# A change to a kernel

A Trainium2 kernel in raw Bass. Each change is traced through the code before it is run; then its result is given, and at the end why.

## The inputs

From the reference program:

~~~python
kernel_name = 'mk_gnn_resnorm_d4_gnn_r8_3fb17f'
~~~

The reference program's inputs, by name, type and shape:

~~~text
x: float32 [6250, 64]
src: int32 [206250]
dst: int32 [206250]
edge_attr_64: float32 [206250, 64]
L0_gnn_M_W: float32 [64, 128]
L0_gnn_M_b: float32 [64]
L0_gnn_U_W: float32 [64, 128]
L0_gnn_U_b: float32 [64]
L1_gnn_W1: float32 [64, 32]
L1_gnn_b1: float32 [32]
L1_gnn_W2: float32 [32, 64]
L1_gnn_b2: float32 [64]
L2_gnn_W_node: float32 [64, 64]
L2_gnn_W_edge: float32 [64, 64]
L2_gnn_attn_query: float32 [4, 16]
L2_gnn_attn_key: float32 [4, 16]
L2_gnn_attn_edge: float32 [4, 16]
L2_gnn_bias: float32 [64]
L3_gnn_W1: float32 [64, 64]
L3_gnn_b1: float32 [64]
L3_gnn_gamma1: float32 [64]
L3_gnn_beta1: float32 [64]
L3_gnn_W2: float32 [64, 64]
L3_gnn_b2: float32 [64]
L3_gnn_gamma2: float32 [64]
L3_gnn_beta2: float32 [64]
~~~

## The kernel

This version passes the check below. Parts that the changes do not touch are left out, as marked.

~~~python
import concourse.bass as bass
from concourse import mybir
from contextlib import ExitStack
F32 = mybir.dt.float32
BF16 = mybir.dt.bfloat16
F8 = mybir.dt.float8e4
I32 = mybir.dt.int32
ALU = mybir.AluOpType
ACT = mybir.ActivationFunctionType
AX = mybir.AxisListType.X
P = 125
D = 64
HEADS = 4
HD = D // HEADS
BIG = 1.0e30
GROUP = 3
BANK = 512
U = 22
BUFS = 3
PAIRS = U // 2
EPS = 1e-5
WIN = 5
WIN_EDGES = 256
WINS = P // WIN
MAX_COUNT = 15
ABUFS = 5
HIST_CHUNKS = 24
FLAG_AT = 0.5
HC = 23
AW = HD + 1
ROW2 = HEADS * AW
def gnn_kernel(nc, a, out):
    N, E = a["x"].shape[0], a["src"].shape[0]
    B, J = N // P, E // P
    CHUNKS = J // U
    ITER = CHUNKS // BUFS
    ABLOCKS = CHUNKS - HIST_CHUNKS
    assert ABLOCKS >= B and HIST_CHUNKS % BUFS == 0 and HIST_CHUNKS * 3 * HC >= J and WINS * WIN == P
    assert B * P == N and J * P == E and CHUNKS * U == J and ITER * BUFS == CHUNKS
    ctx = ExitStack()
    with ctx:
        def sb(name, shape, dt=F32):
            return ctx.enter_context(nc.sbuf_tensor(name, shape, dt))
        sems = {}
        def S(name):
            if name not in sems:
                sems[name] = ctx.enter_context(nc.semaphore(name))
            return sems[name]
        def dram(name, shape):
            return nc.dram_tensor(name, shape, F32, kind="Internal").ap()
        adjacency = nc.dram_tensor("adjacency", [ABLOCKS, P, B * P // 2], BF16, kind="Internal").ap()
        records = dram("records", [E + WIN_EDGES, 2])
        start_node = nc.dram_tensor("start_node", [N, 1], I32, kind="Internal").ap()
# ... lines 54 to 60 left out
        big = sb("big", [P, J * HEADS])
        spare = sb("spare", [128, N])
        cross_sel = spare[0:P, :]
        X = sb("X", [P, B, D])
# ... lines 65 to 77 left out
        ident = sb("ident", [128, 128])
        ones = sb("ones", [P, P])
        tri = sb("tri", [P, P])
        iotaP = sb("iotaP", [P, P], BF16)
        iotaB = sb("iotaB", [P, B], BF16)
# ... lines 83 to 85 left out
        WG = sb("WG", [128, 128])
        WE = sb("WE", [128, 2 * (D + HEADS)])
        WU = sb("WU", [128, D])
        WN = sb("WN", [128, 2 * (D + 2 * HEADS)])
# ... lines 90 to 95 left out
        bias = sb("bias", [P, 11, D])
# ... lines 97 to 112 left out
        rec_all = sb("rec_all", [128, BUFS * WINS * 4])
        rec = [rec_all[:, k * WINS * 4:(k + 1) * WINS * 4].rearrange("p (w c v) -> p w c v", w=WINS, c=2) for k in range(BUFS)]
        key = sb("key", [128, WINS, 2])
        checks = sb("checks", [P, 8])
        flagI = sb("flagI", [P, 1], I32)
        rs_in = sb("rs_in", [P, D])
        rs_out = sb("rs_out", [P, D])
# ... lines 120 to 126 left out
        bmax = sb("bmax", [P, 3, HEADS])
        xe = [big[:, k * U * D:(k + 1) * U * D] for k in range(BUFS)]
        o = BUFS * U * D
        hotP = big[:, o:o + (HC * P + 1) // 2].bitcast(BF16)[:, 0:HC * P].rearrange("p (j n) -> p j n", j=HC)
        o += (HC * P + 1) // 2
        hotB = big[:, o:o + HC * B // 2].bitcast(BF16).rearrange("p (j n) -> p j n", j=HC)
        assert o + HC * B // 2 <= J * HEADS and HC * B % 2 == 0
        XZ = big[:, 0:B * 2 * D].rearrange("p (b f) -> p b f", b=B)
        query = big[:, :].rearrange("p (j h) -> p j h", h=HEADS)
        dstI = Zflat[:, 0:J].bitcast(I32)
        JH = HIST_CHUNKS * 3 * HC
        dstF = Zflat[:, JH:JH + J]
        node_half = Zflat[:, 0:JH].bitcast(BF16)
        pnode, bnode = node_half[:, 0:JH], node_half[:, JH:2 * JH]
# ... lines 141 to 143 left out
        ablock_space = [spare[0:P, n * AB4:(n + 1) * AB4] for n in range(BUFS)]
        ablock = [t.bitcast(F8)[:, 0:B * P].rearrange("p (b d) -> p b d", b=B) for t in ablock_space]
        junk = tmpf[:, 0:AB4].bitcast(F8)[:, 0:B * P].rearrange("p (b d) -> p b d", b=B)
        WK = WIN * B + P
# ... lines 148 to 151 left out
        def pairs_of_bytes(t):
            return t.bitcast(BF16)[:, 0:B * P // 2]
        def parts3(w):
            return big[:, 0:B * 3 * w // 2].bitcast(BF16).rearrange("p (b t f) -> p b t f", b=B, t=3)
        ps = ctx.enter_context(nc.psum_tensor("ps", [128, 8, BANK], F32))
        def v3(t, w, n=B):
            return t[:, 0:n * w].rearrange("p (b f) -> p b f", b=n)
        def chunk3(t, w):
            return t[:, 0:U * w].rearrange("p (j f) -> p j f", j=U)
        def run3(t, w):
            return t[:, 0:w * (U + 1)].rearrange("p (f j) -> p f j", f=w)
        def rowsof(r, i, k):
            v = sums[r].rearrange("(p j) f -> p j f", p=P)
            return v[:, bass.ds(i * (BUFS * U) + k * U, U), :]
        PASSW = (D, 32, 32, ROW2, D, D)
        GCN_NO = {1: 0, 2: 1, 4: 2, 5: 3}
        def seq(r):
            return GCN_NO[r] if r in GCN_NO else r // 3
        def PS(name, r):
            return S(name + "_gcn") if r in GCN_NO else S(name)
        CORRW = (D, 32, 32, ROW2 + HEADS + 1, D, D)
        def units(src, kind):
            if kind == "pair":
                return [src[:, 2 * u:2 * u + 2, :].rearrange("p b f -> p (b f)") for u in range(B // 2)]
            return [src[:, u, :] for u in range(B)]
        T64, T32, T72 = v3(Tflat, D), v3(Tflat, 32), v3(Tflat, D + 2 * HEADS)
        tmp64 = v3(tmpf, D)
        LINEARS = {
# ... lines 180 to 187 left out
        ORDER = list(LINEARS)
# ... lines 189 to 192 left out
        def groups(name):
            us = LINEARS[name][0]
            return [us[i:i + GROUP] for i in range(0, len(us), GROUP)]
        BIASES = ("L0_gnn_M_b", "L0_gnn_U_b", "L1_gnn_b1", "L1_gnn_b2", "L2_gnn_bias", "L3_gnn_b1", "L3_gnn_gamma1",
                  "L3_gnn_beta1", "L3_gnn_b2", "L3_gnn_gamma2", "L3_gnn_beta2")
        W_LOADS = 18 + 4 + len(BIASES)
        HALVES = (range(0, 6), range(6, PAIRS))
        SIDE = ((0, 1, 2), (range(0, 8), range(8, 16), range(16, WINS)))
        PAIRS_W = (WINS + 1) // 2
        def pair_bank(p):
            return 7 if p == PAIRS_W - 1 else 4 + p % 3
        block = ctx.enter_context(nc.Block())
        @block.sync
        def _(sp):
            dense = [None]
            def load(dst, src, sem="loaded"):
                sp.dma_start(dst, src).then_inc(S(sem), 16)
# ... lines 210 to 244 left out
            def store_table(r, src):
                sp.wait_ge(PS("table_ready", r), seq(r) + 1)
                sp.dma_start(tables[r].rearrange("(b p) f -> p b f", p=P), src).then_inc(PS("table", r), 16)
            def gcn_loads(r, src):
                with sp.If(dense[0] == 1):
                    sp.wait_ge(S("parts_ready"), seq(r) + 1)
                    with sp.Fori(0, B // ABUFS) as i:
                        for k in range(ABUFS):
                            sp.wait_ge(S("a_used"), i * ABUFS + (seq(r) * B + k + 1))
                            sp.dma_start(pairs_of_bytes(abuf_space[k]),
                                         adjacency[bass.ds(i * ABUFS + k, 1), :, :].rearrange("a p n -> (a p) n")).then_inc(S(f"a{k}"), 16)
                with sp.Else():
                    store_table(r, src)
            store_table(0, T64)
            edges = a["edge_attr_64"].rearrange("(p j) f -> p j f", p=P)
            def load_edges(i, k):
                sp.wait_ge(S("xt_turned"), (i * BUFS + k) * 2 + 2)
                sp.dma_start(chunk3(xe[k], D), edges[:, bass.ds(i * (BUFS * U) + k * U, U), :]).then_inc(S(f"xe{k}"), 16)
            with sp.Fori(0, HIST_CHUNKS // BUFS) as i:
                for k in range(BUFS):
                    load_edges(i, k)
            sp.wait_ge(S("starts_ready"), 1)
            sp.dma_start(start_node.rearrange("(b p) a -> p b a", p=P), startnI[:, :].unsqueeze(2), allow_slow_non_contiguous=True).then_inc(S("starts_put"), 16)
            sp.wait_ge(S("starts_put"), 16)
            sp.dma_start(starts[:, 0:N // WIN].unsqueeze(2), start_node.rearrange("(w d) a -> a w d", d=WIN)[:, :, 0:1],
                         allow_slow_non_contiguous=True).then_inc(S("starts_back"), 16)
            sp.wait_ge(S("starts_back"), 16)
            with sp.Fori(HIST_CHUNKS // BUFS, ITER) as i:
                for k in range(BUFS):
                    load_edges(i, k)
                    sp.wait_ge(S("rec_used"), i * BUFS + (k + 1 - HIST_CHUNKS))
                    for w in range(WINS):
                        at = (i * BUFS - (HIST_CHUNKS - k)) * WINS + w
                        first = sp.value_load(starts[0:1, bass.ds(at, 1)], min_val=0, max_val=E)
                        sp.dma_start(rec[k][:, w, :, :].rearrange("p c v -> p (c v)"),
                                     records[bass.ds(first, WIN_EDGES), :].rearrange("(p c) v -> p (c v)", c=2)).then_inc(S(f"rec{k}"), 16)
            sp.wait_ge(S("flag_ready"), 1)
            dense[0] = sp.value_load(flagI[0:1, 0:1], min_val=0, max_val=1)
            gcn_loads(1, T32)
            gcn_loads(2, T32)
            sp.wait_ge(S("table_ready"), 2)
            sp.dma_start(tables[3].rearrange("(b p) f -> p b f", p=P), T72[:, :, 0:ROW2]).then_inc(S("table"), 16)
            sp.dma_start(query_table.rearrange("(b p) f -> p b f", p=P), T72[:, :, ROW2:ROW2 + HEADS]).then_inc(S("query_table"), 16)
            sp.dma_start(query_start[0:E, :].rearrange("(p j) h -> p (j h)", p=P), big[:, :]).then_inc(S("query_zero"), 16)
            sp.wait_ge(S("query_put"), 16 * B)
            sp.dma_start(big[:, :], query_start[0:E, :].rearrange("(p j) h -> p (j h)", p=P)).then_inc(S("query_back"), 16)
            gcn_loads(4, T64)
            gcn_loads(5, T64)
# ... lines 293 to 315 left out
            def gather(dst, table, index, sem):
                g.indirect_dma_start(out=dst, out_offset=None, in_=table,
                                     in_offset=bass.IndirectOffsetOnAxis(ap=index, axis=0)).then_inc(sem, 16)
            def edge_pass(r):
                w = PASSW[r]
                r0 = seq(r) * CHUNKS
                g.wait_ge(PS("table", r), 16 * (seq(r) + 1))
                with g.Fori(0, ITER) as i:
                    for k in range(BUFS):
                        g.wait_ge(PS("idx_ready", r), i * BUFS + (r0 + k + 1))
                        g.sem_inc(S("gather_begun"), 1)
                        for j in range(U):
                            gather(chunk3(gath[k], w)[:, j, :], tables[r], idx[k][:, j:j + 1], PS(f"gathered{k}", r))
            def node_gather(r):
                w = sums[r].shape[1]
                g.wait_ge(PS("stored", r), 16 * (CHUNKS * (seq(r) + 1) + 1))
                g.wait_ge(S("ends_ready"), 1)
                g.wait_ge(PS("z_free", r), seq(r) + 1)
                for b in range(B):
                    gather(v3(Zflat, w)[:, b, :], sums[r], endI[:, b:b + 1], PS("nodes_gathered", r))
# ... lines 336 to 357 left out
        def _(pe):
            def linear(name):
                _, w, ncol = LINEARS[name]
                gs, base = groups(name), group_base[name]
                pe.wait_ge(S("in_" + name), 1)
                def turn(n):
                    q = base + n
                    if q >= 2:
                        pe.wait_ge(S("lin_copied"), q - 1)
                    for i, u in enumerate(gs[n]):
                        last = pe.transpose(ps[:, q % 2, i * P:(i + 1) * P], u, ident[0:P, 0:P])
                    last.then_inc(S("lin_turned"), 1)
                turn(0)
                for n in range(len(gs)):
                    if n + 1 < len(gs):
                        turn(n + 1)
                    q = base + n
                    pe.wait_ge(S("lin_copied"), q + 1)
                    if q >= 2:
                        pe.wait_ge(S("lin_taken"), q - 1)
                    for i in range(len(gs[n])):
                        last = pe.matmul(ps[0:P, 2 + q % 2, i * ncol:(i + 1) * ncol], lin_in[q % 2][:, i, :], w[:, 0:ncol],
                                         start=True, stop=True)
                    last.then_inc(S("lin_done"), 1)
            def crossing(r, rhs):
                w = CORRW[r]
                per = min(8, BANK // w)
                pe.wait_ge(PS("cross_in", r), seq(r) + 1)
                for b in range(B):
                    last = pe.matmul(ps[0:P, b // per, (b % per) * w:(b % per + 1) * w], cross_sel[:, b * P:(b + 1) * P], rhs,
                                     start=True, stop=True)
                last.then_inc(PS("cross_out", r), 1)
            def gcn_products(r, rhs):
                w = PASSW[r]
                with pe.If(dense == 1):
                    pe.wait_ge(S("parts_ready"), seq(r) + 1)
                    with pe.Fori(0, B // ABUFS) as i:
                        for k in range(ABUFS):
# ... lines 396 to 398 left out
                            for b in range(B):
                                last = pe.matmul(ps[0:P, k, 0:3 * w], abuf[k][:, b, :],
                                                 parts3(w)[:, b, :, :].rearrange("p t f -> p (t f)"), start=(b == 0), stop=(b == B - 1))
                            last.then_inc(S("a_used"), 1)
                with pe.Else():
                    crossing(r, rhs)
            def column_sums(n):
                pe.wait_ge(S("colsum_in"), n + 1)
                pe.matmul(ps[0:P, 7, 0:D], ones[:, :], nt[:, 0, :], start=True, stop=True).then_inc(S("colsum_out"), 1)
            pe.wait_ge(S("loaded_w"), 16 * W_LOADS)
            pe.wait_ge(S("pool_const"), 13)
            pe.transpose(ps[:, 0, 0:128], srcG[:, :], ident[:, :])
            pe.transpose(ps[:, 1, 0:128], srcE[:, :], ident[:, :])
            pe.transpose(ps[:, 2, 0:D], srcU[:, :], ident[0:D, 0:D]).then_inc(S("w_turned"), 1)
            linear("message")
            pe.wait_ge(S("hist_zero"), 1)
            pe.matmul(ps[0:P, 7, 0:B], hotP[:, 0, :], hotB[:, 0, :], start=True, stop=False, skip_group_check=True).then_inc(S("hot_used"), 1)
            pe.sem_inc(S("xt_turned"), 2 * BUFS)
            pe.sem_inc(S("a_used"), ABUFS)
            def turn_edges(i, k, h):
                q = (i * BUFS + k) * 2 + h
                if h == 0:
                    pe.wait_ge(S(f"xe{k}"), i * 16 + 16)
                pe.wait_ge(S("xt_copied"), q + 1)
                for u in HALVES[h]:
                    v = u - HALVES[h][0]
                    last = pe.transpose(ps[:, v // 4, (v % 4) * P:(v % 4 + 1) * P], xe[k][:, u * 2 * D:(u + 1) * 2 * D], ident[0:P, 0:P])
                last.then_inc(S("xt_turned"), 1)
            def edge_products(i, k, h):
                q = (i * BUFS + k) * 2 + h
                pe.wait_ge(S("xt_copied"), q + 2)
                pe.wait_ge(S("edge_taken"), q + 1)
                for u in HALVES[h]:
                    v = u - HALVES[h][0]
                    last = pe.matmul(ps[0:P, 2 + v // 3, (v % 3) * 136:(v % 3 + 1) * 136], xT[:, u, :], WE[:, :], start=True, stop=True)
                last.then_inc(S("edge_done"), 1)
            def hist(i, k, part):
                n = (i * BUFS + k) * 3 + part
                pe.wait_ge(S("hot_ready"), n + 1)
                for j in range(HC):
                    last = pe.matmul(ps[0:P, 7, 0:B], hotP[:, j, :], hotB[:, j, :], start=False, stop=False, skip_group_check=True)
                last.then_inc(S("hot_used"), 1)
            def windows(i, k, ws):
                for w in ws:
                    at = (i * BUFS - (HIST_CHUNKS - k)) * WINS + w
                    pair = (i * BUFS - (HIST_CHUNKS - k)) * PAIRS_W + w // 2
                    pe.wait_ge(S("winhot"), at + 1)
                    if w % 2 == 0:
                        pe.wait_ge(S("win_copied"), pair + 1)
                    bank = pair_bank(w // 2)
                    hb = winhot[w % 4]
                    for c in range(2):
                        last = pe.matmul(ps[0:P, bank, WIN * B * (w % 2):WIN * B * (w % 2 + 1)],
                                         hb[:, 2 * WIN * B + c * P:2 * WIN * B + (c + 1) * P],
                                         hb[:, c * WIN * B:(c + 1) * WIN * B], start=(c == 0), stop=(c == 1))
                    last.then_inc(S("win_done"), 1)
            for lo, hi, side in ((0, HIST_CHUNKS // BUFS, hist), (HIST_CHUNKS // BUFS, ITER, windows)):
                with pe.Fori(lo, hi) as i:
                    for k in range(BUFS):
                        turn_edges(i, k, 0)
                        side(i, k, SIDE[side is windows][0])
                        edge_products(i, k, 0)
                        turn_edges(i, k, 1)
                        side(i, k, SIDE[side is windows][1])
                        edge_products(i, k, 1)
                        side(i, k, SIDE[side is windows][2])
                if side is hist:
                    pe.wait_ge(S("cum_in"), 1)
                    pe.matmul(ps[0:P, 7, 64:64 + B], tri_incl[:, :], deg[:, :], start=True, stop=True)
                    pe.matmul(ps[0:P, 7, 128:128 + B], ones[:, :], deg[:, :], start=True, stop=True).then_inc(S("cum_out"), 1)
                    pe.wait_ge(S("cum_in"), 2)
                    pe.matmul(ps[0:P, 7, 192:192 + B], shift4[:, :], cum[:, :], start=True, stop=True).then_inc(S("cum_out"), 1)
            pe.wait_ge(S("checks_in"), 1)
            pe.matmul(ps[0:P, 7, 256:257], ones[:, :], checks[:, 0:1], start=True, stop=True).then_inc(S("checks_out"), 1)
            pe.wait_ge(S("flag_ready"), 1)
            dense = pe.value_load(flagI[0:1, 0:1], min_val=0, max_val=1)
            crossing(0, chunk3(rows, D)[:, U - 1, :])
# ... lines 476 to 496 left out
        def _(act):
            def linear(name):
                base = group_base[name]
                for n, us in enumerate(groups(name)):
                    q = base + n
                    act.wait_ge(S("lin_turned"), q + 1)
                    if q >= 2:
                        act.wait_ge(S("lin_done"), q - 1)
                    w = len(us)
                    act.copy(lin_in[q % 2][:, 0:w, :], ps[:, q % 2, 0:w * P].rearrange("p (u n) -> p u n", u=w)).then_inc(S("lin_copied"), 1)
            root_n = [0]
            def root(w=B):
                root_n[0] += 1
                act.wait_ge(S("root_in"), root_n[0])
                act.activation(rs_out[:, 0:w], rs_in[:, 0:w], ACT.Sqrt).then_inc(S("root_out"), 1)
            def expand(r, c, w):
                act.wait_ge(PS("keepc_ready", r), c + (seq(r) * CHUNKS + 1))
                act.copy(run3(factor, w)[:, :, 1:U + 1],
                         keepc[:, :].unsqueeze(1).to_broadcast([P, w, U])).then_inc(PS("factor_ready", r), 1)
            def store_rows(r, i, k, w):
                c = i * BUFS + k
                c1 = c + (seq(r) * CHUNKS + 1)
                act.wait_ge(PS("scanned", r), c1)
                act.wait_ge(PS("stored", r), c1 * 16)
                full = sums[r].shape[1]
                v = chunk3(rows, full)
                if full > w:
                    act.copy(v[:, :, w:full], mrun[:, :, 1:U + 1].rearrange("p h j -> p j h")).then_inc(S("rows_max"), 1)
                    act.wait_ge(S("rows_max"), c + 1)
                act.copy(v[:, :, 0:w], run3(runs, w)[:, :, 1:U + 1].rearrange("p f j -> p j f")).then_inc(PS("rows_ready", r), 1)
                act.wait_ge(PS("rows_ready", r), c + (seq(r) * CHUNKS + 2))
                act.dma_start(rowsof(r, i, k), v).then_inc(PS("stored", r), 16)
# ... lines 529 to 533 left out
            act.sem_inc(S("win_copied"), 3)
            act.sem_inc(S("xt_copied"), 1)
            linear("message")
            def copy_turned(i, k, h):
                q = (i * BUFS + k) * 2 + h
                act.wait_ge(S("xt_turned"), q + (2 * BUFS + 1))
                act.wait_ge(S("edge_done"), q + 1)
                n, at = len(HALVES[h]), HALVES[h][0]
                act.copy(xT[:, at:at + 4, :], ps[:, 0, 0:4 * P].rearrange("p (u n) -> p u n", n=P))
                act.copy(xT[:, at + 4:at + n, :], ps[:, 1, 0:(n - 4) * P].rearrange("p (u n) -> p u n", n=P)).then_inc(S("xt_copied"), 1)
            def relu(i, k):
                v = run3(values, D)[:, :, 1:U + 1]
                act.wait_ge(S("edge_taken"), (i * BUFS + k) * 2 + 3)
                act.activation(v, v, ACT.Relu).then_inc(S("messages_ready"), 1)
            def copy_windows(i, k, pairs):
                at = (i * BUFS - (HIST_CHUNKS - k)) * WINS
                if 0 in pairs:
                    act.wait_ge(S(f"block_stored{k}"), (i - (HIST_CHUNKS // BUFS - 1)) * 16)
                for p in pairs:
                    n = min(2, WINS - 2 * p)
                    act.wait_ge(S("win_done"), at + (2 * p + n + 4))
                    act.sem_inc(S("copy_begun"), 1)
                    act.copy(ablock[k][:, :, 2 * p * WIN:(2 * p + n) * WIN].rearrange("p b (w d) -> p w d b", w=n),
                             ps[0:P, pair_bank(p), 0:n * WIN * B].rearrange("p (w d b) -> p w d b", w=n, d=WIN),
                             saturate=False).then_inc(S("win_copied"), 1)
            def finish_block(i, k):
                n = i * BUFS - (HIST_CHUNKS - k)
                act.wait_ge(S("win_copied"), n * PAIRS_W + (PAIRS_W + 3))
                act.wait_ge(S("carried"), n + (HIST_CHUNKS - BUFS + 1))
                act.sem_inc(S("copy_begun"), 1)
                act.activation(junk, ablock[k], ACT.Relu, bias=checks[:, 7:8], accum_out=checks[:, 1 + k:2 + k],
                               saturate=False).then_inc(S("checked"), 1)
                act.dma_start(adjacency[bass.ds(n, 1), :, :].rearrange("a p n -> (a p) n"),
                              pairs_of_bytes(ablock_space[k])).then_inc(S(f"block_stored{k}"), 16)
            with act.Fori(0, HIST_CHUNKS // BUFS) as i:
                for k in range(BUFS):
                    expand(0, i * BUFS + k, D)
                    copy_turned(i, k, 0)
                    copy_turned(i, k, 1)
                    relu(i, k)
                    store_rows(0, i, k, D)
            root()
            with act.Fori(HIST_CHUNKS // BUFS, ITER) as i:
                for k in range(BUFS):
                    expand(0, i * BUFS + k, D)
                    copy_turned(i, k, 0)
                    copy_windows(i, k, range(0, 4))
                    copy_turned(i, k, 1)
                    copy_windows(i, k, range(4, 8))
                    relu(i, k)
                    copy_windows(i, k, range(8, PAIRS_W))
                    finish_block(i, k)
                    store_rows(0, i, k, D)
            act.wait_ge(S("flag_ready"), 1)
            dense = act.value_load(flagI[0:1, 0:1], min_val=0, max_val=1)
# ... lines 589 to 626 left out
        def _(dve):
            done = [0]
            def do(ins):
                done[0] += 1
                ins.then_inc(S("dve"), 1)
                dve.wait_ge(S("dve"), done[0])
            def tell(name, n=1):
                dve.sem_inc(S(name), n)
            TT, TS, STT, CP = dve.tensor_tensor, dve.tensor_scalar, dve.scalar_tensor_tensor, dve.tensor_copy
            def over(t, w):
                return t.unsqueeze(2).to_broadcast([P, t.shape[1], w])
            def row(t, n):
                return t.unsqueeze(1).to_broadcast([P, n, t.shape[1]])
# ... lines 640 to 642 left out
            tell("zeroed")
            do(dve.memset(keep[:, 0:1], 0.0))
            do(dve.memset(factor[:, :], 0.0))
            do(dve.memset(hotP, 0.0))
            do(dve.memset(hotB, 0.0))
            tell("hist_zero")
            dve.wait_ge(S("loaded_idx"), 64)
            do(CP(srcI[:, J:J + BUFS * U], srcI[:, 0:BUFS * U]))
# ... lines 651 to 654 left out
            def divide(t, quotient, remainder):
                do(TS(qI, t, 1.0 / P, -0.496, ALU.mult, ALU.add))
                do(CP(q, qI))
                do(STT(rest, q, -float(P), t, ALU.mult, ALU.add))
                do(TS(off, rest, 0.0, None, ALU.is_lt))
                do(TT(q, q, off, ALU.subtract))
                do(STT(rest, off, float(P), rest, ALU.mult, ALU.add))
                do(TS(off, rest, float(P), None, ALU.is_ge))
                do(TT(quotient, q, off, ALU.add))
                do(STT(remainder, off, -float(P), rest, ALU.mult, ALU.add))
# ... lines 665 to 692 left out
            def take(name, n, us, ins):
                dve.wait_ge(S("lin_done"), group_base[name] + n + 1)
                ins(n, us).then_inc(S("lin_taken"), 1)
                dve.wait_ge(S("lin_taken"), group_base[name] + n + 1)
            def product(name, op):
                ncol = LINEARS[name][2]
                per = 2 if len(LINEARS[name][0]) < B else 1
                for n, us in enumerate(groups(name)):
                    nb = len(us) * per
                    b0 = n * GROUP * per
                    v = ps[0:P, 2 + (group_base[name] + n) % 2, 0:len(us) * ncol].rearrange("p (b f) -> p b f", b=nb)
                    take(name, n, us, lambda n, us: op(v, b0, nb))
            def rsqrt(t, w=B):
                do(CP(rs_in[:, 0:w], t))
                tell("root_in")
                roots[0] += 1
                dve.wait_ge(S("root_out"), roots[0])
                y, z = nt[:, 2, 0:w], nt[:, 3, 0:w]
                do(dve.reciprocal(y, rs_out[:, 0:w]))
                do(TT(z, y, y, ALU.mult))
                do(TT(z, z, rs_in[:, 0:w], ALU.mult))
                do(TS(z, z, -0.5, 1.5, ALU.mult, ALU.add))
                do(TT(t, y, z, ALU.mult))
            roots = [0]
            def layer_norm():
                m, v = nt[:, 0, 0:B], nt[:, 1, 0:B]
                do(dve.tensor_reduce(m, X[:, :, :], AX, ALU.add))
                do(TS(m, m, 1.0 / D, None, ALU.mult))
                do(TT(X[:, :, :], X[:, :, :], over(m, D), ALU.subtract))
                do(TT(tmp64, X[:, :, :], X[:, :, :], ALU.mult))
                do(dve.tensor_reduce(v, tmp64, AX, ALU.add))
                do(TS(v, v, 1.0 / D, EPS, ALU.mult, ALU.add))
                rsqrt(v)
                do(TT(X[:, :, :], X[:, :, :], over(v, D), ALU.mult))
            def copy_keep(r, i, k):
                TS(keepc[:, :], keep[:, bass.ds(i * (BUFS * U) + k * U, U)], 1.0, None, ALU.mult).then_inc(PS("keepc_ready", r), 1)
            def first_indices():
                for k in range(BUFS):
                    CP(idx[k][:, :], srcI[:, k * U:(k + 1) * U]).then_inc(S("idx_ready"), 1)
                dve.wait_ge(S("idx_ready"), BUFS)
            def next_indices(r, i, k):
                TS(idx[k][:, :], srcI[:, bass.ds(i * (BUFS * U) + (BUFS + k) * U, U)], 1, None, ALU.mult).then_inc(PS("idx_ready", r), 1)
            def scan(r, c, w):
                gc = c + (seq(r) * CHUNKS + 1)
                dve.wait_ge(PS("factor_ready", r), gc)
                dve.wait_ge(PS("rows_ready", r), gc)
                dve.tensor_tensor_scan(runs[:, 0:w * (U + 1)], factor[:, 0:w * (U + 1)], values[:, 0:w * (U + 1)], 0.0,
                                       ALU.mult, ALU.add).then_inc(PS("scanned", r), 1)
                dve.wait_ge(PS("scanned", r), gc)
                CP(run3(values, w)[:, :, 0:1], run3(runs, w)[:, :, U:U + 1]).then_inc(PS("carried", r), 1)
                dve.wait_ge(PS("carried", r), gc)
            def finish_sums(r):
                w, n0 = PASSW[r], seq(r) + 1
                dve.wait_ge(PS("rows_ready", r), n0 * CHUNKS + 1)
                tell(("cross_in_gcn" if r in GCN_NO else "cross_in"))
                dve.wait_ge(PS("nodes_gathered", r), 16 * B * n0)
                z = v3(Zflat, w)
                do(TT(z, z, over(mask[:, :], w), ALU.mult))
                dve.wait_ge(PS("cross_out", r), n0)
                for n in range(0, B, 8):
                    m = min(8, B - n)
                    do(TT(z[:, n:n + m, :], z[:, n:n + m, :], ps[0:P, n // 8, 0:m * w].rearrange("p (b f) -> p b f", b=m), ALU.add))
                return z
# ... lines 756 to 797 left out
            BRANCH = 32
            dense = [None]
            product("message", lambda v, b0, nb: TT(T64[:, b0:b0 + nb, :], v, row(bias[:, 0, :], nb), ALU.add))
            tell("table_ready")
            do(dve.memset(values[:, :], 0.0))
            do(dve.memset(checks[:, :], 0.0))
            do(dve.memset(checks[:, 7:8], -float(MAX_COUNT)))
            first_indices()
            tell("edge_taken")
            tell("edge_done", 2)
# ... lines 808 to 812 left out
            def take_edges(i, k, h):
# ... lines 814 to 823 left out
                for bank, at, n in banks:
                    v = ps[0:P, bank, 0:n * 68].rearrange("p (j f) -> p f j", j=n)
                    last = TT(run3(values, D)[:, :, 1 + at:1 + at + n], g3[:, at:at + n, :].rearrange("p j f -> p f j"), v[:, 0:D, :], ALU.add)
                last.then_inc(S("edge_taken"), 1)
                dve.wait_ge(S("edge_taken"), q + 2)
            def hist(i, k, part):
                n = (i * BUFS + k) * 3 + part
                dve.wait_ge(S("hot_used"), n + 1)
                at = bass.ds((i * BUFS + k) * (3 * HC) + part * HC, HC)
                TT(hotP, pnode[:, at].unsqueeze(2).to_broadcast([P, HC, P]), iotaP[:, :].unsqueeze(1).to_broadcast([P, HC, P]), ALU.is_equal)
                TT(hotB, bnode[:, at].unsqueeze(2).to_broadcast([P, HC, B]),
                   iotaB[:, :].unsqueeze(1).to_broadcast([P, HC, B]), ALU.is_equal).then_inc(S("hot_ready"), 1)
            def window_keys(i, k):
                n = i * BUFS - (HIST_CHUNKS - k)
                dve.wait_ge(S(f"rec{k}"), (i - (HIST_CHUNKS // BUFS - 1)) * (16 * WINS))
                TT(key[:, :, :], rec[k][:, :, :, 0], win_off[:, :].unsqueeze(2).to_broadcast([128, WINS, 2]), ALU.subtract).then_inc(S("keys_ready"), 1)
                dve.wait_ge(S("keys_ready"), n * 2 + 1)
                TS(win_off[:, :], win_off[:, :], float(P * B), None, ALU.add).then_inc(S("keys_ready"), 1)
                dve.wait_ge(S("keys_ready"), n * 2 + 2)
            def windows(i, k, ws):
                for w in ws:
                    at = (i * BUFS - (HIST_CHUNKS - k)) * WINS + w
                    dve.wait_ge(S("win_done"), at + (4 if w == 0 else 1))
                    hb = winhot[w % 4]
                    for c in range(2):
                        TS(hb[:, c * WIN * B:(c + 1) * WIN * B], iotaW[:, :], key[:, w, c:c + 1], None, ALU.is_equal)
                        last = TS(hb[:, 2 * WIN * B + c * P:2 * WIN * B + (c + 1) * P], iotaP128[:, :], rec[k][:, w, c, 1:2], None, ALU.is_equal)
                    last.then_inc(S("winhot"), 1)
            for lo, hi, side in ((0, HIST_CHUNKS // BUFS, hist), (HIST_CHUNKS // BUFS, ITER, windows)):
                with dve.Fori(lo, hi) as i:
                    for k in range(BUFS):
                        c = i * BUFS + k
# ... lines 856 to 865 left out
                        if side is windows:
                            n = c - HIST_CHUNKS
                            dve.wait_ge(S("winhot"), n * WINS + WINS)
                            dve.sem_inc(S("rec_used"), 1)
                        dve.wait_ge(S("messages_ready"), c + 1)
                        if side is windows:
                            dve.wait_ge(S("checked"), n + 1)
                            TT(checks[:, 0:1], checks[:, 0:1], checks[:, 1 + k:2 + k], ALU.max).then_inc(S("check_kept"), 1)
                            dve.wait_ge(S("check_kept"), n + 1)
                        scan(0, c, D)
                if side is windows:
                    break
                dve.wait_ge(S("hot_used"), HIST_CHUNKS * 3 + 1)
                do(CP(deg[:, :], ps[0:P, 7, 0:B]))
                tell("cum_in")
                dve.wait_ge(S("cum_out"), 1)
# ... lines 882 to 905 left out
            tell("x_fixed")
            dve.wait_ge(S("win_copied"), ABLOCKS * PAIRS_W + 3)
            for k in range(BUFS):
                dve.wait_ge(S(f"block_stored{k}"), 16 * (ABLOCKS // BUFS + 1))
            dve.wait_ge(S("win_done"), ABLOCKS * WINS + 4)
            tell("spare_free")
            tell("checks_in")
            dve.wait_ge(S("checks_out"), 1)
            do(TS(flagI[:, :], ps[0:P, 7, 256:257], FLAG_AT, None, ALU.is_le))
            tell("flag_ready")
# ... lines 916 to 958 left out
                    def ldo(ins):
                        n[0] += 1
                        ins.then_inc(S("dve"), 1)
                        dve.wait_ge(S("dve"), c * STEPS + (loop_base + n[0]))
# ... lines 963 to 1021 left out
            CW = CORRW[3]
# ... lines 1023 to 1081 left out
def kernel(**inputs):
# ... lines 1083 to 1087 left out
    for name, value in inputs.items():
        v = np.ascontiguousarray(value)
        arrays[name] = v
        args[name] = nc.dram_tensor(name, v.shape, mybir.dt.from_np(v.dtype), kind="ExternalInput").ap()
    out = nc.dram_tensor("out", inputs["x"].shape, F32, kind="ExternalOutput").ap()
# ... lines 1093 to 1096 left out
~~~

## The check

Each version is built for the chip and then run in the instruction-level simulator with its race detector on. The run must end, and the outputs must be finite and agree with the reference within bounds. A version can fail by a data race, a semaphore race, a deadlock, NaN or inf, wrong values, a read of memory that it has not written, or a refusal by the build. The simulator fills memory that was never written with NaN and refuses most reads of bytes that still belong to an earlier tile. The race detector takes semaphore waits and drains, with what follows from them, as order. Queue order serves between TensorE's matmuls and transposes, except in the row-tile case below; on another engine it does not order a compute instruction's write after an earlier compute instruction's read, whatever the distance. It also counts as data races, when nothing orders them, two engines on one PSUM bank and 32-partition quadrant, reads included; two matmuls from different row tiles of one tiling mode into one bank and quadrant; and two Pool instructions in which different Q7 cores both read or both write the same 16 partitions, the cores being counted from each operand's start partition. A wait on an engine's compute instruction covers its earlier compute instructions. Most reads of SBUF or PSUM bytes last written under another tensor's name are refused, padding included.

## Change 1, to the kernel above

~~~diff
--- before.py
+++ after.py
@@ -26,7 +26,8 @@
 ABUFS = 5
 HIST_CHUNKS = 24
 FLAG_AT = 0.5
-HC = 23
+HC = 12
+HSTEPS = 6
 AW = HD + 1
 ROW2 = HEADS * AW
 def gnn_kernel(nc, a, out):
@@ -35,7 +36,7 @@
     CHUNKS = J // U
     ITER = CHUNKS // BUFS
     ABLOCKS = CHUNKS - HIST_CHUNKS
-    assert ABLOCKS >= B and HIST_CHUNKS % BUFS == 0 and HIST_CHUNKS * 3 * HC >= J and WINS * WIN == P
+    assert ABLOCKS >= B and HIST_CHUNKS % BUFS == 0 and HIST_CHUNKS * HSTEPS * HC >= J and WINS * WIN == P
     assert B * P == N and J * P == E and CHUNKS * U == J and ITER * BUFS == CHUNKS
     ctx = ExitStack()
     with ctx:
@@ -113,7 +114,9 @@
         rec_all = sb("rec_all", [128, BUFS * WINS * 4])
         rec = [rec_all[:, k * WINS * 4:(k + 1) * WINS * 4].rearrange("p (w c v) -> p w c v", w=WINS, c=2) for k in range(BUFS)]
         key = sb("key", [128, WINS, 2])
-        checks = sb("checks", [P, 8])
+        checks = sb("checks", [P, 16])
+        check_max, check_bias = checks[:, 0:3], checks[:, 15:16]
+        check_parts = [checks[:, 3 + 3 * k:6 + 3 * k] for k in range(BUFS)]
         flagI = sb("flagI", [P, 1], I32)
         rs_in = sb("rs_in", [P, D])
         rs_out = sb("rs_out", [P, D])
@@ -127,14 +130,17 @@
         bmax = sb("bmax", [P, 3, HEADS])
         xe = [big[:, k * U * D:(k + 1) * U * D] for k in range(BUFS)]
         o = BUFS * U * D
-        hotP = big[:, o:o + (HC * P + 1) // 2].bitcast(BF16)[:, 0:HC * P].rearrange("p (j n) -> p j n", j=HC)
-        o += (HC * P + 1) // 2
-        hotB = big[:, o:o + HC * B // 2].bitcast(BF16).rearrange("p (j n) -> p j n", j=HC)
-        assert o + HC * B // 2 <= J * HEADS and HC * B % 2 == 0
+        hotP, hotB = [], []
+        for n in range(2):
+            hotP.append(big[:, o:o + HC * P // 2].bitcast(BF16).rearrange("p (j n) -> p j n", j=HC))
+            o += HC * P // 2
+            hotB.append(big[:, o:o + HC * B // 2].bitcast(BF16).rearrange("p (j n) -> p j n", j=HC))
+            o += HC * B // 2
+        assert o <= J * HEADS and HC % 2 == 0 and HSTEPS % 2 == 0
         XZ = big[:, 0:B * 2 * D].rearrange("p (b f) -> p b f", b=B)
         query = big[:, :].rearrange("p (j h) -> p j h", h=HEADS)
         dstI = Zflat[:, 0:J].bitcast(I32)
-        JH = HIST_CHUNKS * 3 * HC
+        JH = HIST_CHUNKS * HSTEPS * HC
         dstF = Zflat[:, JH:JH + J]
         node_half = Zflat[:, 0:JH].bitcast(BF16)
         pnode, bnode = node_half[:, 0:JH], node_half[:, JH:2 * JH]
@@ -197,7 +203,7 @@
                   "L3_gnn_beta1", "L3_gnn_b2", "L3_gnn_gamma2", "L3_gnn_beta2")
         W_LOADS = 18 + 4 + len(BIASES)
         HALVES = (range(0, 6), range(6, PAIRS))
-        SIDE = ((0, 1, 2), (range(0, 8), range(8, 16), range(16, WINS)))
+        SIDE = ((range(0, 2), range(2, 4), range(4, HSTEPS)), (range(0, 8), range(8, 16), range(16, WINS)))
         PAIRS_W = (WINS + 1) // 2
         def pair_bank(p):
             return 7 if p == PAIRS_W - 1 else 4 + p % 3
@@ -278,6 +284,7 @@
                         first = sp.value_load(starts[0:1, bass.ds(at, 1)], min_val=0, max_val=E)
                         sp.dma_start(rec[k][:, w, :, :].rearrange("p c v -> p (c v)"),
                                      records[bass.ds(first, WIN_EDGES), :].rearrange("(p c) v -> p (c v)", c=2)).then_inc(S(f"rec{k}"), 16)
+            sp.sem_inc(S("xe0"), 16)
             sp.wait_ge(S("flag_ready"), 1)
             dense[0] = sp.value_load(flagI[0:1, 0:1], min_val=0, max_val=1)
             gcn_loads(1, T32)
@@ -412,17 +419,18 @@
             pe.transpose(ps[:, 2, 0:D], srcU[:, :], ident[0:D, 0:D]).then_inc(S("w_turned"), 1)
             linear("message")
             pe.wait_ge(S("hist_zero"), 1)
-            pe.matmul(ps[0:P, 7, 0:B], hotP[:, 0, :], hotB[:, 0, :], start=True, stop=False, skip_group_check=True).then_inc(S("hot_used"), 1)
+            pe.matmul(ps[0:P, 7, 0:B], hotP[0][:, 0, :], hotB[0][:, 0, :], start=True, stop=False, skip_group_check=True).then_inc(S("hist_begun"), 1)
+            pe.sem_inc(S("hot_used"), 2)
             pe.sem_inc(S("xt_turned"), 2 * BUFS)
             pe.sem_inc(S("a_used"), ABUFS)
             def turn_edges(i, k, h):
                 q = (i * BUFS + k) * 2 + h
                 if h == 0:
-                    pe.wait_ge(S(f"xe{k}"), i * 16 + 16)
+                    pe.wait_ge(S(f"xe{k % BUFS}"), (i + k // BUFS) * 16 + 16)
                 pe.wait_ge(S("xt_copied"), q + 1)
                 for u in HALVES[h]:
                     v = u - HALVES[h][0]
-                    last = pe.transpose(ps[:, v // 4, (v % 4) * P:(v % 4 + 1) * P], xe[k][:, u * 2 * D:(u + 1) * 2 * D], ident[0:P, 0:P])
+                    last = pe.transpose(ps[:, v // 4, (v % 4) * P:(v % 4 + 1) * P], xe[k % BUFS][:, u * 2 * D:(u + 1) * 2 * D], ident[0:P, 0:P])
                 last.then_inc(S("xt_turned"), 1)
             def edge_products(i, k, h):
                 q = (i * BUFS + k) * 2 + h
@@ -432,12 +440,12 @@
                     v = u - HALVES[h][0]
                     last = pe.matmul(ps[0:P, 2 + v // 3, (v % 3) * 136:(v % 3 + 1) * 136], xT[:, u, :], WE[:, :], start=True, stop=True)
                 last.then_inc(S("edge_done"), 1)
-            def hist(i, k, part):
-                n = (i * BUFS + k) * 3 + part
-                pe.wait_ge(S("hot_ready"), n + 1)
-                for j in range(HC):
-                    last = pe.matmul(ps[0:P, 7, 0:B], hotP[:, j, :], hotB[:, j, :], start=False, stop=False, skip_group_check=True)
-                last.then_inc(S("hot_used"), 1)
+            def hist(i, k, parts):
+                for part in parts:
+                    pe.wait_ge(S("hot_ready"), (i * BUFS + k) * HSTEPS + (part + 1))
+                    for j in range(HC):
+                        last = pe.matmul(ps[0:P, 7, 0:B], hotP[part % 2][:, j, :], hotB[part % 2][:, j, :], start=False, stop=False, skip_group_check=True)
+                    last.then_inc(S("hot_used"), 1)
             def windows(i, k, ws):
                 for w in ws:
                     at = (i * BUFS - (HIST_CHUNKS - k)) * WINS + w
@@ -452,15 +460,16 @@
                                          hb[:, 2 * WIN * B + c * P:2 * WIN * B + (c + 1) * P],
                                          hb[:, c * WIN * B:(c + 1) * WIN * B], start=(c == 0), stop=(c == 1))
                     last.then_inc(S("win_done"), 1)
+            turn_edges(0, 0, 0)
             for lo, hi, side in ((0, HIST_CHUNKS // BUFS, hist), (HIST_CHUNKS // BUFS, ITER, windows)):
                 with pe.Fori(lo, hi) as i:
                     for k in range(BUFS):
-                        turn_edges(i, k, 0)
-                        side(i, k, SIDE[side is windows][0])
                         edge_products(i, k, 0)
                         turn_edges(i, k, 1)
+                        side(i, k, SIDE[side is windows][0])
+                        edge_products(i, k, 1)
+                        turn_edges(i, k + 1, 0)
                         side(i, k, SIDE[side is windows][1])
-                        edge_products(i, k, 1)
                         side(i, k, SIDE[side is windows][2])
                 if side is hist:
                     pe.wait_ge(S("cum_in"), 1)
@@ -469,7 +478,8 @@
                     pe.wait_ge(S("cum_in"), 2)
                     pe.matmul(ps[0:P, 7, 192:192 + B], shift4[:, :], cum[:, :], start=True, stop=True).then_inc(S("cum_out"), 1)
             pe.wait_ge(S("checks_in"), 1)
-            pe.matmul(ps[0:P, 7, 256:257], ones[:, :], checks[:, 0:1], start=True, stop=True).then_inc(S("checks_out"), 1)
+            pe.wait_ge(S("xt_copied"), 2 * CHUNKS + 2)
+            pe.matmul(ps[0:P, 7, 256:257], ones[:, :], check_parts[0][:, 0:1], start=True, stop=True).then_inc(S("checks_out"), 1)
             pe.wait_ge(S("flag_ready"), 1)
             dense = pe.value_load(flagI[0:1, 0:1], min_val=0, max_val=1)
             crossing(0, chunk3(rows, D)[:, U - 1, :])
@@ -556,33 +566,37 @@
                     act.copy(ablock[k][:, :, 2 * p * WIN:(2 * p + n) * WIN].rearrange("p b (w d) -> p w d b", w=n),
                              ps[0:P, pair_bank(p), 0:n * WIN * B].rearrange("p (w d b) -> p w d b", w=n, d=WIN),
                              saturate=False).then_inc(S("win_copied"), 1)
-            def finish_block(i, k):
-                n = i * BUFS - (HIST_CHUNKS - k)
-                act.wait_ge(S("win_copied"), n * PAIRS_W + (PAIRS_W + 3))
-                act.wait_ge(S("carried"), n + (HIST_CHUNKS - BUFS + 1))
+            def check_counts(i, k, part):
+                pairs = WIN_PAIRS[part]
+                lo, hi = pairs[0] * 2 * WIN, min((pairs[-1] + 1) * 2, WINS) * WIN
+                act.wait_ge(S("win_copied"), (i * BUFS - (HIST_CHUNKS - k)) * PAIRS_W + (pairs[-1] + 1 + 3))
                 act.sem_inc(S("copy_begun"), 1)
-                act.activation(junk, ablock[k], ACT.Relu, bias=checks[:, 7:8], accum_out=checks[:, 1 + k:2 + k],
-                               saturate=False).then_inc(S("checked"), 1)
-                act.dma_start(adjacency[bass.ds(n, 1), :, :].rearrange("a p n -> (a p) n"),
-                              pairs_of_bytes(ablock_space[k])).then_inc(S(f"block_stored{k}"), 16)
+                return act.activation(junk[:, :, lo:hi], ablock[k][:, :, lo:hi], ACT.Relu, bias=check_bias,
+                                      accum_out=check_parts[k][:, part:part + 1], saturate=False)
+            WIN_PAIRS = (range(0, 4), range(4, 8), range(8, PAIRS_W))
+            copy_turned(0, 0, 0)
             with act.Fori(0, HIST_CHUNKS // BUFS) as i:
                 for k in range(BUFS):
+                    copy_turned(i, k, 1)
                     expand(0, i * BUFS + k, D)
-                    copy_turned(i, k, 0)
-                    copy_turned(i, k, 1)
+                    copy_turned(i, k + 1, 0)
                     relu(i, k)
                     store_rows(0, i, k, D)
             root()
             with act.Fori(HIST_CHUNKS // BUFS, ITER) as i:
                 for k in range(BUFS):
+                    copy_turned(i, k, 1)
                     expand(0, i * BUFS + k, D)
-                    copy_turned(i, k, 0)
-                    copy_windows(i, k, range(0, 4))
-                    copy_turned(i, k, 1)
-                    copy_windows(i, k, range(4, 8))
+                    copy_windows(i, k, WIN_PAIRS[0])
+                    check_counts(i, k, 0)
+                    copy_windows(i, k, WIN_PAIRS[1])
+                    copy_turned(i, k + 1, 0)
                     relu(i, k)
-                    copy_windows(i, k, range(8, PAIRS_W))
-                    finish_block(i, k)
+                    check_counts(i, k, 1)
+                    copy_windows(i, k, WIN_PAIRS[2])
+                    check_counts(i, k, 2).then_inc(S("checked"), 1)
+                    act.dma_start(adjacency[bass.ds(i * BUFS - (HIST_CHUNKS - k), 1), :, :].rearrange("a p n -> (a p) n"),
+                                  pairs_of_bytes(ablock_space[k])).then_inc(S(f"block_stored{k}"), 16)
                     store_rows(0, i, k, D)
             act.wait_ge(S("flag_ready"), 1)
             dense = act.value_load(flagI[0:1, 0:1], min_val=0, max_val=1)
@@ -643,8 +657,8 @@
             tell("zeroed")
             do(dve.memset(keep[:, 0:1], 0.0))
             do(dve.memset(factor[:, :], 0.0))
-            do(dve.memset(hotP, 0.0))
-            do(dve.memset(hotB, 0.0))
+            do(dve.memset(hotP[0], 0.0))
+            do(dve.memset(hotB[0], 0.0))
             tell("hist_zero")
             dve.wait_ge(S("loaded_idx"), 64)
             do(CP(srcI[:, J:J + BUFS * U], srcI[:, 0:BUFS * U]))
@@ -801,7 +815,8 @@
             tell("table_ready")
             do(dve.memset(values[:, :], 0.0))
             do(dve.memset(checks[:, :], 0.0))
-            do(dve.memset(checks[:, 7:8], -float(MAX_COUNT)))
+            do(dve.memset(check_bias, -float(MAX_COUNT)))
+            tell("checked")
             first_indices()
             tell("edge_taken")
             tell("edge_done", 2)
@@ -826,13 +841,15 @@
                     last = TT(run3(values, D)[:, :, 1 + at:1 + at + n], g3[:, at:at + n, :].rearrange("p j f -> p f j"), v[:, 0:D, :], ALU.add)
                 last.then_inc(S("edge_taken"), 1)
                 dve.wait_ge(S("edge_taken"), q + 2)
-            def hist(i, k, part):
-                n = (i * BUFS + k) * 3 + part
-                dve.wait_ge(S("hot_used"), n + 1)
-                at = bass.ds((i * BUFS + k) * (3 * HC) + part * HC, HC)
-                TT(hotP, pnode[:, at].unsqueeze(2).to_broadcast([P, HC, P]), iotaP[:, :].unsqueeze(1).to_broadcast([P, HC, P]), ALU.is_equal)
-                TT(hotB, bnode[:, at].unsqueeze(2).to_broadcast([P, HC, B]),
-                   iotaB[:, :].unsqueeze(1).to_broadcast([P, HC, B]), ALU.is_equal).then_inc(S("hot_ready"), 1)
+            def hist(i, k, parts):
+                for part in parts:
+                    n = (i * BUFS + k) * HSTEPS + part
+                    dve.wait_ge(S("hot_used"), n + 1)
+                    at = bass.ds((i * BUFS + k) * (HSTEPS * HC) + part * HC, HC)
+                    TT(hotP[part % 2], pnode[:, at].unsqueeze(2).to_broadcast([P, HC, P]),
+                       iotaP[:, :].unsqueeze(1).to_broadcast([P, HC, P]), ALU.is_equal)
+                    TT(hotB[part % 2], bnode[:, at].unsqueeze(2).to_broadcast([P, HC, B]),
+                       iotaB[:, :].unsqueeze(1).to_broadcast([P, HC, B]), ALU.is_equal).then_inc(S("hot_ready"), 1)
             def window_keys(i, k):
                 n = i * BUFS - (HIST_CHUNKS - k)
                 dve.wait_ge(S(f"rec{k}"), (i - (HIST_CHUNKS // BUFS - 1)) * (16 * WINS))
@@ -849,6 +866,11 @@
                         TS(hb[:, c * WIN * B:(c + 1) * WIN * B], iotaW[:, :], key[:, w, c:c + 1], None, ALU.is_equal)
                         last = TS(hb[:, 2 * WIN * B + c * P:2 * WIN * B + (c + 1) * P], iotaP128[:, :], rec[k][:, w, c, 1:2], None, ALU.is_equal)
                     last.then_inc(S("winhot"), 1)
+            def keep_checks(n, k):
+                dve.wait_ge(S("checked"), n + 1)
+                TT(check_max, check_max, check_parts[k], ALU.max).then_inc(S("check_kept"), 1)
+                dve.wait_ge(S("check_kept"), n + 1)
+            dve.wait_ge(S("hist_begun"), 1)
             for lo, hi, side in ((0, HIST_CHUNKS // BUFS, hist), (HIST_CHUNKS // BUFS, ITER, windows)):
                 with dve.Fori(lo, hi) as i:
                     for k in range(BUFS):
@@ -867,15 +889,12 @@
                             n = c - HIST_CHUNKS
                             dve.wait_ge(S("winhot"), n * WINS + WINS)
                             dve.sem_inc(S("rec_used"), 1)
+                            keep_checks(n, k - 1)
                         dve.wait_ge(S("messages_ready"), c + 1)
-                        if side is windows:
-                            dve.wait_ge(S("checked"), n + 1)
-                            TT(checks[:, 0:1], checks[:, 0:1], checks[:, 1 + k:2 + k], ALU.max).then_inc(S("check_kept"), 1)
-                            dve.wait_ge(S("check_kept"), n + 1)
                         scan(0, c, D)
                 if side is windows:
                     break
-                dve.wait_ge(S("hot_used"), HIST_CHUNKS * 3 + 1)
+                dve.wait_ge(S("hot_used"), HIST_CHUNKS * HSTEPS + 2)
                 do(CP(deg[:, :], ps[0:P, 7, 0:B]))
                 tell("cum_in")
                 dve.wait_ge(S("cum_out"), 1)
@@ -909,6 +928,8 @@
                 dve.wait_ge(S(f"block_stored{k}"), 16 * (ABLOCKS // BUFS + 1))
             dve.wait_ge(S("win_done"), ABLOCKS * WINS + 4)
             tell("spare_free")
+            keep_checks(ABLOCKS, BUFS - 1)
+            do(dve.tensor_reduce(check_parts[0][:, 0:1], check_max, AX, ALU.max))
             tell("checks_in")
             dve.wait_ge(S("checks_out"), 1)
             do(TS(flagI[:, :], ps[0:P, 7, 256:257], FLAG_AT, None, ALU.is_le))
~~~

### Trace

1. The diff in order.
   - Constants: HC 23→12, new HSTEPS=6; assert `HIST_CHUNKS * HSTEPS * HC >= J`.
   - `checks` goes from 8 to 16 columns: max 0:3, parts 3:12, bias column 15.
   - hotP and hotB become two buffers each inside `big`; JH becomes 24·6·12 = 1728 (was 24·3·23 = 1656), which shifts `dstF`, `pnode`, `bnode`.
   - SIDE holds ranges of hist parts.
   - Sync: `sp.sem_inc(S("xe0"), 16)` after the second load loop.
   - PE: `hist_begun`, `hot_used` seeded with 2; `turn_edges` takes k=3 as the next trip's k=0; one turn is hoisted before the loops and each chunk turns its successor's first half; a wait on `xt_copied` before the check product.
   - ACT: `copy_turned` is pipelined the same way; `finish_block` becomes three `check_counts`; the `carried` wait goes.
   - DVE: memsets, a `checked` seed, `hist` over parts, `keep_checks` one chunk late, final `tensor_reduce`.

2. Space. `o` starts at 3·22·64 = 4224 words, plus 2·(750 + 6B). It was 4224 + 1438 + 11.5B, so growth is 62 + B/2 words of an existing tensor, bounded by `assert o <= J * HEADS`. Since 1656 ≥ J was the old bound and J is a multiple of 66, the largest J is 1650, giving 6600 words; B ≤ 51 from `2 * WIN * B` columns in a bank, so at most 6336 are used in that case. The size of Zflat and the fill of `pnode` beyond J are in left-out lines; no guess there.

3. Do the two hot buffers get overwritten early? DVE step n waits `hot_used >= n + 1`; with seed 2 that means n-1 PE steps are done, 0..n-2. Buffer `part % 2` was last read at step n-2, since HSTEPS is even. For n=0 the single starting matmul reads hotP[0][:, 0, :] and `dve.wait_ge(S("hist_begun"), 1)` covers it. Final count: 24·6 + 2 = 146, as DVE waits. Buffer 1 needs no memset, as DVE writes it whole before PE reads it. Closed.

4. The transpose chain counts. With q = 2c + h, `turn_edges` waits `xt_copied >= q + 1` (seed 1), so copies 0..q-1 have emptied banks 0 and 1. `copy_turned` waits `xt_turned >= q + 7` (seed 6), its own turn, and `edge_done >= q + 1` (seed 2), products 0..q-2, which frees the xT half. `edge_products` waits `xt_copied >= q + 2`, its own copy. First trip: turn 0, copy 0, product 0, turn 1, copy 1, product 1, turn 2. The chain holds inside the loops.

5. Can the added `sp.sem_inc(S("xe0"), 16)` satisfy the wait for the last real xe0 load? The last real wait is ITER·16, reached in turn_edges(ITER-2, 3, 0). SP's last `rec_used` wait is for n = c - 24 with c = 3·ITER - 1. The seed of `rec_used` is left out; a seed of 3 would make that wait imply the windows of chunk 3·ITER - 4. DVE's last window there waits on `win_done` for windows up to about w=20, in SIDE[1][2], which PE issues after turn_edges(ITER-2, 3, 0). With that seed the order follows, and the dummy last turn waits ITER·16 + 16, which needs the added increment. Its final copy makes `xt_copied` 2·CHUNKS + 2, the value PE waits for.

6. Now the same k=3 turn at the seam between the two loops. HIST_CHUNKS // BUFS = 8, so the hist loop runs i = 0..7. At i=7, k=2 PE executes in order: edge_products(7,2,0), turn_edges(7,2,1), hist parts 0 and 1, edge_products(7,2,1), `turn_edges(i, k + 1, 0)`, then hist parts 2..5. The turn has k+1 = 3 and h=0, so it waits `xe0 >= (7 + 1) * 16 + 16` = 144, nine loads.

7. Who supplies the ninth xe0 increment? SP's first loop is `sp.Fori(0, HIST_CHUNKS // BUFS)`: eight loads on xe0, value 128. SP then stands at `sp.wait_ge(S("starts_ready"), 1)`, stores `startnI`, reads it back, and only after `starts_back` enters the second loop, whose load_edges(8, 0) is the ninth. The added sem_inc is later still, after all those loads. No other printed line increments xe0, and the change adds none between.

8. Can `starts_ready` come before the hist parts end? Its increment is in left-out lines. What it announces is `startnI`, the node start offsets. The printed chain to them is: DVE `wait_ge(S("hot_used"), HIST_CHUNKS * HSTEPS + 2)`, the copy of bank 7 to `deg`, `tell("cum_in")`, PE's `tri_incl` and `ones` products under `if side is hist`, then `cum_out`. Starts are prefix sums of that histogram, so they follow all of it. The hidden increment is therefore inferred from data flow, but the flow leaves no earlier place for it.

9. Count at the stop. PE has finished hist steps 0..(23·6 + 1) = 139, so 140 steps and `hot_used` = 142. DVE needs 146 before it can copy `deg`, and its step 142 (n + 1 = 143) already waits for PE step 140. PE's steps 140..143 stand behind its wait for 144 on xe0. SP waits for `starts_ready`, which follows DVE's 146. The cycle is PE → SP → DVE → PE. ACT stops too at copy_turned(7, 3, 0), whose turn never runs, and holds up relu and store_rows of chunk 23.

10. Would queue behaviour let PE go past? The wait sits before the transposes and hist matmuls in PE's program. The tensor page of the Trainium skill allows only weight loads to be pulled ahead; matmuls start and complete in program order. In the earlier version chunk 24 was turned only after the hist block and its cum products, so SP could get through.

11. Remaining places. `keep_checks(n, k - 1)` at k=0 uses index -1, buffer 2, the previous chunk; `checked` is seeded 1, so n + 1 means n blocks checked. For n=0 it reads columns zeroed by the memset. ACT rewrites parts[k] three chunks later, after store_rows has waited on a `scanned` that DVE issues after the keep. The final reduce writes check_parts[0] column 0 after `checked` reaches ABLOCKS + 1. Nothing fails here.

12. Weighing: the seam cycle is independent of timing, and is met at the end of chunk 23, before any window phase. The forecast is a hang, with PE stopped on xe0 at 144 while it holds 128. What remains uncertain is only the unseen increment of `starts_ready`.

Verdict before the run: it deadlocks (chance of passing: 4 in 100).

### Result

The version deadlocked.

~~~text
DeadlockException: Deadlock detected!
simulate(): machine quiescent with 5 timeline(s) still parked — deadlock:
  Core 0: PE waits for SP, SP waits for DVE, DVE waits for PE.
  The program has branches, so an instruction said to be still to come may never run.
  Core 0: PE is stuck at I-12510 (FusedRegOps, just before kernel.py:433): xe0 (Sem109) is 128 and must be >= 144. SP I-168 (DMACopy, kernel.py:268) would add 16, but comes 6 instructions after I-146, where SP is stuck; 1 more instruction would add to it.
  Core 0: SP is stuck at I-146 (DMACopy, kernel.py:273): starts_ready (Sem112) is 0 and must be >= 1. DVE I-9501 (EventSemaphore, just before kernel.py:912) would add 1, but comes 25 instructions after I-12634, where DVE is stuck.
  Core 0: DVE is stuck at I-12634 (FusedRegOps, just before kernel.py:849): hot_used (Sem163) is 142 and must be >= 143. PE I-4555 (Matmult, kernel.py:447) adds 1 on each pass of its loop, and PE is stuck in that loop at I-12510; 17 more instructions would add to it.
  Core 0: ACT is stuck at I-7776 (RegisterAlu, just before kernel.py:552): xt_turned (Sem108) is 54 and must be >= 55. PE I-4538 (Matmult, kernel.py:433) adds 1 on each pass of its loop, and PE is stuck in that loop at I-12510; 11 more instructions would add to it.
  Core 0: PL is stuck at I-2009 (EventSemaphore, just before kernel.py:324): idx_ready (Sem136) is 27 and must be >= 28. DVE I-9077 (TensorScalarPtr, kernel.py:748) adds 1 on each pass of its loop, and DVE is stuck in that loop at I-12634; 8 more instructions would add to it.
~~~

## Trying a fix

Steps 6, 7 and 9 name this fault: PE needs xe0 at 144, holds 128, and SP's ninth load stands behind `starts_ready`. DVE's missing 143 closes the ring. The repair tried here issues that one load before the `starts_ready` wait, exactly once.

~~~diff
--- before.py
+++ after.py
@@ -270,4 +270,6 @@
                 for k in range(BUFS):
                     load_edges(i, k)
+            seam = HIST_CHUNKS // BUFS
+            load_edges(seam, 0)
             sp.wait_ge(S("starts_ready"), 1)
             sp.dma_start(start_node.rearrange("(b p) a -> p b a", p=P), startnI[:, :].unsqueeze(2), allow_slow_non_contiguous=True).then_inc(S("starts_put"), 16)
@@ -276,13 +278,15 @@
                          allow_slow_non_contiguous=True).then_inc(S("starts_back"), 16)
             sp.wait_ge(S("starts_back"), 16)
-            with sp.Fori(HIST_CHUNKS // BUFS, ITER) as i:
-                for k in range(BUFS):
-                    load_edges(i, k)
-                    sp.wait_ge(S("rec_used"), i * BUFS + (k + 1 - HIST_CHUNKS))
-                    for w in range(WINS):
-                        at = (i * BUFS - (HIST_CHUNKS - k)) * WINS + w
-                        first = sp.value_load(starts[0:1, bass.ds(at, 1)], min_val=0, max_val=E)
-                        sp.dma_start(rec[k][:, w, :, :].rearrange("p c v -> p (c v)"),
-                                     records[bass.ds(first, WIN_EDGES), :].rearrange("(p c) v -> p (c v)", c=2)).then_inc(S(f"rec{k}"), 16)
+            for lo, hi in ((seam, seam + 1), (seam + 1, ITER)):
+                with sp.Fori(lo, hi) as i:
+                    for k in range(BUFS):
+                        if k > 0 or lo > seam:
+                            load_edges(i, k)
+                        sp.wait_ge(S("rec_used"), i * BUFS + (k + 1 - HIST_CHUNKS))
+                        for w in range(WINS):
+                            at = (i * BUFS - (HIST_CHUNKS - k)) * WINS + w
+                            first = sp.value_load(starts[0:1, bass.ds(at, 1)], min_val=0, max_val=E)
+                            sp.dma_start(rec[k][:, w, :, :].rearrange("p c v -> p (c v)"),
+                                         records[bass.ds(first, WIN_EDGES), :].rearrange("(p c) v -> p (c v)", c=2)).then_inc(S(f"rec{k}"), 16)
             sp.sem_inc(S("xe0"), 16)
             sp.wait_ge(S("flag_ready"), 1)
~~~

The early load waits for `xt_turned` at 50, that is, both halves of chunk 21, the last reader of `xe[0]`. PE has passed that point, so xe0 reaches 144 and the ring opens. Later loads keep their order and xe0 its total. Risks are the second copy of the record loads, left-out lines that may use `big` while the starts are computed, and the window phase, which has not yet run with the new order. Chance of passing: 80 in 100.

The patched version passed the check.

The pass confirms that `load_edges(seam, 0)` opens the ring, and that the left-out lines tolerate this load while the starts are computed; the patched version was not run on a chip. The patch cures the fault. It gives up no overlap and no part of the change, only a second copy of the record loads in SP's program. The split into two loops serves to skip the repeated load and was not tested alone.

## Why change 1 failed

The rule that decides the case comes from the code: a wait must not stand, in program order, before work that its own increment depends on. Before the change, chunk 24 was turned only after the histogram products, so SP could pass `starts_ready` first.

A chip would be harmed too (not run): these waits are unsatisfiable on any timing, which the Trainium skill's page on debugging hangs lists as a cause of kernel hangs.

The trace in hindsight. The forecast was right, by the real cause. Steps 6 to 9 decided it, and they hold; ACT's stop at `copy_turned(7, 3, 0)` also fits, with q = 48 and 48+7 = 55. Step 1 lists `pnode` among the views that shift, but `node_half[:, 0:JH]` starts at column 0 in both versions and only grows; `dstF` and `bnode` do shift. Step 8 inferred the hidden `starts_ready` increment from data flow; the message confirms that it comes after DVE's stuck wait. Step 5 assumed a `rec_used` seed of 3 from left-out lines; no result prints it, though the patched version keeps `sp.sem_inc(S("xe0"), 16)` and passes. Step 2 left the size of Zflat open; the failing version ran, so it built.

To carry over. When work is pipelined one step ahead across a loop boundary, take the last trip's look-ahead wait and check that its producer is not placed behind a wait that needs work later on the same queue.
